# A change to a kernel

A Trainium2 kernel in raw Bass. Each change is traced through the code before it is run; then its result is given, and at the end why.

## The inputs

From the reference program:

~~~python
kernel_name = 'mk_xattn_seq_d4_seqx_r4_0947b1'
~~~

The reference program's inputs, by name, type and shape:

~~~text
x: float32 [4, 512, 256]
ctx_1024: float32 [4, 512, 256]
mask_BxSxS_ik0: int32 [4, 512, 512]
mask_BxSxS2_if1: int32 [4, 512, 512]
mask_BxSxS2_ik0: int32 [4, 512, 512]
L0_xattn_Wq1: float32 [16, 256, 16]
L0_xattn_Wk1: float32 [16, 256, 16]
L0_xattn_Wv1: float32 [16, 256, 16]
L0_xattn_Wq2: float32 [16, 256, 16]
L0_xattn_Wk2: float32 [16, 256, 16]
L0_xattn_Wv2: float32 [16, 256, 16]
L0_xattn_ln1_g: float32 [256]
L0_xattn_ln1_b: float32 [256]
L0_xattn_ln2_g: float32 [256]
L0_xattn_ln2_b: float32 [256]
L0_xattn_ln3_g: float32 [256]
L0_xattn_ln3_b: float32 [256]
L0_xattn_fc1_w: float32 [256, 256]
L0_xattn_fc1_b: float32 [256]
L0_xattn_fc2_w: float32 [256, 256]
L0_xattn_fc2_b: float32 [256]
L1_xattn_norm1_w: float32 [256]
L1_xattn_norm2_w: float32 [256]
L1_xattn_norm3_w: float32 [256]
L1_xattn_sa_wq: float32 [256, 256]
L1_xattn_sa_wk: float32 [256, 256]
L1_xattn_sa_wv: float32 [256, 256]
L1_xattn_sa_wo: float32 [256, 256]
L1_xattn_ca_wq: float32 [256, 256]
L1_xattn_ca_wk: float32 [256, 256]
L1_xattn_ca_wv: float32 [256, 256]
L1_xattn_ca_wo: float32 [256, 256]
L1_xattn_gate_w: float32 [8, 256]
L1_xattn_exp_w1: float32 [8, 1024, 256]
L1_xattn_exp_w2: float32 [8, 256, 1024]
L1_xattn_sh_w1: float32 [1024, 256]
L1_xattn_sh_w2: float32 [256, 1024]
L2_xattn_sa_wq: float32 [256, 256]
L2_xattn_sa_bq: float32 [256]
L2_xattn_sa_wk: float32 [256, 256]
L2_xattn_sa_bk: float32 [256]
L2_xattn_sa_wv: float32 [256, 256]
L2_xattn_sa_bv: float32 [256]
L2_xattn_sa_wo: float32 [256, 256]
L2_xattn_sa_bo: float32 [256]
L2_xattn_ca_wq: float32 [256, 256]
L2_xattn_ca_bq: float32 [256]
L2_xattn_ca_wk: float32 [256, 256]
L2_xattn_ca_bk: float32 [256]
L2_xattn_ca_wv: float32 [256, 256]
L2_xattn_ca_bv: float32 [256]
L2_xattn_ca_wo: float32 [256, 256]
L2_xattn_ca_bo: float32 [256]
L2_xattn_ff_w1: float32 [256, 1024]
L2_xattn_ff_b1: float32 [1024]
L2_xattn_ff_w2: float32 [1024, 256]
L2_xattn_ff_b2: float32 [256]
L2_xattn_ln1_g: float32 [256]
L2_xattn_ln1_b: float32 [256]
L2_xattn_ln2_g: float32 [256]
L2_xattn_ln2_b: float32 [256]
L2_xattn_ln3_g: float32 [256]
L2_xattn_ln3_b: float32 [256]
L3_xattn_Wq: float32 [256, 256]
L3_xattn_bq: float32 [256]
L3_xattn_Wk: float32 [256, 256]
L3_xattn_bk: float32 [256]
L3_xattn_Wv: float32 [256, 256]
L3_xattn_bv: float32 [256]
L3_xattn_gamma: float32 [256]
L3_xattn_beta: float32 [256]
~~~

## The kernel

This version passes the check below. Parts that the changes do not touch are left out, as marked.

~~~python
from contextlib import ExitStack
import concourse.bass as bass
from concourse import mybir
F32 = mybir.dt.float32
F32R = mybir.dt.float32r
BF16 = mybir.dt.bfloat16
I32 = mybir.dt.int32
U32 = mybir.dt.uint32
ALU = mybir.AluOpType
ACT = mybir.ActivationFunctionType
AX = mybir.AxisListType
B, S, D = 4, 512, 256
P = 128
KB = D // P
QT = S // P
NT = B * QT
E, HID = 8, 4 * D
HB = HID // P
SLOTS = 512
G = SLOTS // P
GS = 2 * G
# ... lines 22 to 25 left out
ROW_HIGH, ROW_PEN, ROW_LOW = 3, 7, 35
class Stage:
    def __init__(self, name, dk=16, causal=False, mask=None, length=False, kv="self", rms=False,
                 wo=False, bias=False, ln=True, eps=1e-5):
        self.name, self.dk, self.causal, self.mask, self.length = name, dk, causal, mask, length
        self.kv, self.rms, self.wo, self.bias, self.ln, self.eps = kv, rms, wo, bias, ln, eps
        self.heads = D // dk
        self.slot = 2 * dk
        self.per_group = P // self.slot
# ... lines 35 to 44 left out
ATT = [
    Stage("L0 self", causal=True, length=True),
    Stage("L0 cross", length=True, kv="mctx"),
# ... lines 48 to 51 left out
    Stage("L3", dk=32, causal=True, kv="ctx", bias=True, eps=1e-6),
]
SL = 2 * P
TILES = (2 * NT * P + E * (SL - 1)) // SL
HALVES = 2 * TILES
class Feed:
    def __init__(self, hb):
        self.hb = hb
        self.width = hb * P * 2 * KB
        self.chunks = self.width // S
        self.blocks = QT * hb
# ... lines 63 to 69 stand in the diff
        total = self.start = 1 if unit == 1 else 0
        for st in ORDER:
            self.base[st] = total
            total += (per.get(st, 0) * B + (after or {}).get(st, 0)) * unit
        self.total = total
    def at(self, st, b, k):
        b, off = b if isinstance(b, tuple) else (b, 0)
        per = self.per.get(st, 0) * self.unit
        return b * per + (self.base[st] + off * per + k * self.unit)
class Tally:
    def __init__(self, sem, unit=1):
        self.sem, self.unit, self.count, self.value = sem, unit, 0, {}
    def mark(self, *key):
        self.count += self.unit
        self.value[key] = self.count
    def at(self, *key):
        return self.sem, self.value.get(key, 0)
# ... lines 87 to 92 left out
    for qt in range(QT):
# ... lines 94 to 131 left out
        for st in stages:
# ... lines 133 to 159 left out
def build(nc, io, ctx):
    def sb(name, shape, dt):
        return ctx.enter_context(nc.sbuf_tensor(name, shape, dt))
    def sem(name):
        return ctx.enter_context(nc.semaphore(name))
    def signal(name, unit=1, after=None, **per):
# ... lines 166 to 170 left out
        return Signal(sem(name), out, unit, after)
    def tally(name, unit=1):
        return Tally(sem(name), unit)
    att = {f"a{n}": s for n, s in enumerate(ATT)}
    X = sb("X", [P, NT, D], F32)
# ... lines 176 to 178 left out
    raw = sb("raw", [P, 2 * KB * HID], F32)
    wcolf = sb("wcolf", [P, HB], F32)
    wrowf = sb("wrowf", [P, 3, D], F32)
    y = sb("y", [P, 2, D], F32)
    xh = sb("xh", [P, 2, D], F32)
    junk = sb("junk", [P, D], F32)
    identf = sb("identf", [P, P], F32)
# ... lines 186 to 202 left out
    SB = [ctx.enter_context(nc.psum_tensor(f"scores{n}", [P, 2, S], F32)) for n in range(2)]
    RB = [ctx.enter_context(nc.psum_tensor(f"ring{n}", [P, S], F32)) for n in range(3)]
    OB = ctx.enter_context(nc.psum_tensor("outputs", [P, S], F32))
    RING = [SB[n // 2][:, n % 2, :] for n in range(4)]
    OUTS = [RB[0], RB[1], OB, RB[2]]
# ... lines 208 to 213 left out
    c_blank = sem("c_blank")
    c_fixed = sem("c_fixed")
    c_static = sem("c_static")
# ... lines 217 to 233 left out
    c_kv = tally("c_kv", 16)
# ... lines 235 to 249 left out
    def counted(name, f):
        return Signal(sem(name), {}, 1, {st: f(FEED[st]) for st in FEED})
    token_blocks = {st: QT * KB for st in FEED}
    c_raw = sem("c_raw")
    c_rawb = sem("c_rawb")
    c_turned = Signal(sem("c_turned"), {}, 1, token_blocks)
    c_thigh = Signal(sem("c_thigh"), {}, 1, token_blocks)
    c_tlow = Signal(sem("c_tlow"), {}, 1, token_blocks)
    c_whigh = counted("c_whigh", lambda f: f.chunks)
    c_wlow = counted("c_wlow", lambda f: f.chunks)
# ... lines 260 to 262 left out
    c_h = counted("c_h", lambda f: NT)
    c_hD = counted("c_hD", lambda f: NT)
# ... lines 265 to 299 left out
    m_sum = [sem(f"m_sum{b}") for b in range(B)]
# ... lines 301 to 306 left out
    def wait_x(eng, st, b):
        before = ORDER[ORDER.index(st) - 1]
        if st == "a0":
            eng.wait_ge(*((c_x0, 16) if type(b) is int and b == 0 else (c_x, 16)))
        elif before == "moe":
            eng.wait_ge(m_x, b + 1)
        elif before in FEED:
            eng.wait_ge(c_xout.sem, c_xout.at(before, b, QT))
        else:
            eng.wait_ge(*x_done[before, b, QT - 1])
# ... lines 317 to 329 left out
    def moments(dve, st, b, qt):
        r = qt % 2
        dve.drain()
        dve.bn_stats(bn[:, r, :], y[:, r, :])
        dve.drain()
        dve.bn_aggr(mv[:, r, :], bn[:, r, :]).then_inc(c_var.sem, 1)
    def centre(dve, st, b, qt):
        r = qt % 2
        dve.wait_ge(c_rstd.sem, c_rstd.at(st, b, qt + 1))
# ... lines 339 to 344 stand in the diff
            return
        hb = D // P if st == "f0" else HB
# ... lines 347 to 377 stand in the diff
        if masked:
            ints = sb("ints", [P, QT, D], F32)
            maski = ints[:, :, :].rearrange("p q d -> p (q d)").bitcast(I32).rearrange("p (q n) -> p q n", q=2)
# ... lines 381 to 384 left out
        if length:
            cn = ints
            tables = swapped[0:8, :].rearrange("p (t k n) -> p t k n", t=2, k=KB)
            pen, energy = tables[:, 0, :, :].bitcast(F32R), tables[:, 1, :, :]
            amax = sb("amax", [P, 2, QT], F32)
# ... lines 390 to 398 stand in the diff
            if kind == "S":
                for e in range(2):
                    ring["S", j, n, e] = len(turns)
                    turns.append((c_rD, ("S", j, n, e)))
            elif kind in RINGED:
                ring[kind, j, n] = len(turns)
                by = "D" if kind == "V" and att[units[j][0]].bias else RINGED[kind][n]
# ... lines 406 to 411 left out
        def fresh(j):
            m = j // 4
            return length and not att[units[m][0]].length and att[units[m - 1][0]].length
        def stack_transfers(j):
            return 9 if att[units[j // 4][0]].length or fresh(j) else 7
# ... lines 417 to 484 left out
        def _(sp):
            def weights(n):
                k = n % 2
                sp.dma_start(wt[:, k, :, :], io[f"w{n}"]).then_inc(c_w[k], 16)
                sp.dma_start(wcol[:, k, :], io[f"col{n}"]).then_inc(c_w[k], 16)
                sp.dma_start(wrow[:, k, :, :], io[f"row{n}"]).then_inc(c_w[k], 16)
            def same(src, count):
                return src.unsqueeze(1).to_broadcast([src.shape[0], count, src.shape[1]])
            def stack(j):
# ... lines 494 to 505 left out
                sp.dma_start(stacks[ROW_HIGH:P:32, 2 * u:2 * u + 2, 0, :].bitcast(F32),
                             same(fixed[0:4, 0, :], 2)).then_inc(done, 16)
# ... lines 508 to 517 left out
            def minimum_rows(j):
# ... lines 519 to 521 left out
                for t in range(2):
                    sp.dma_start(stacks[ROW_HIGH:P:32, 2 * u + t, 0, :].bitcast(F32),
                                 mrow[4 * t:4 * t + 4, j % 2, :].bitcast(F32)).then_inc(done, 16)
            if first:
                tokens = io["x"].rearrange("b (q p) d -> p (b q) d", p=P)
                sp.dma_start(X[:, 0:QT, :], tokens[:, 0:QT, :]).then_inc(c_x0, 16)
                sp.dma_start(identf[:, :], io["identf"]).then_inc(c_first, 16)
                weights(0)
                for dst, name in ((identb, "identb"), (causal, "causal"), (iota, "iota"), (gw, "gw"),
                                  (iota8, "iota8"), (norm3, "norm3")):
                    sp.dma_start(dst[(slice(None),) * len(dst.shape)], io[name]).then_inc(c_const, 16)
                sp.dma_start(X[:, QT:NT, :], tokens[:, QT:NT, :]).then_inc(c_x, 16)
                weights(1)
# ... lines 535 to 548 stand in the diff
                if kind == "mrows":
# ... lines 550 to 555 stand in the diff
                if kind == "cnld":
                    _, b, _, _ = stage_of(j)
                    sp.wait_ge(*c_ring.at("c", j - 1, 1))
                    sp.dma_start(cn[:, :, :], io["ctx"][b:b + 1, :, :]
                                 .rearrange("o (q p) d -> p (o q) d", p=P)).then_inc(c_cn.sem, 16)
                if kind == "maskld":
                    _, b, a, _ = stage_of(j)
# ... lines 563 to 565 left out
                    sp.dma_start(maski[:, :, :], io[f"mask{a.mask}"][b:b + 1, n * 2 * P:(n + 1) * 2 * P, :]
# ... lines 567 to 574 left out
                if kind == "wload":
                    st, b, _, _ = stage_of(j)
                    before = ORDER[ORDER.index(st) - 1]
                    sp.wait_ge(*x_done[f"a{int(st[1:]) - 1}", B - 1, QT - 1])
                    weights(int(st[1:]) + 1)
                if kind == "rawload":
                    st, _, _, _ = stage_of(j)
                    if st == "a0":
                        sp.wait_ge(m_cleared, 32)
                    if st == "a2":
                        sp.wait_ge(*c_rD.at("fy", base + 7, QT - 1))
                    load_feed(sp, RAW[st])
                if kind == "ln" and last and n == QT - 1:
                    _, b, _, _ = stage_of(j)
                    for t in range(QT):
                        sp.wait_ge(*c_done.at(j, t))
                    sp.dma_start(io["out"][b:b + 1, :, :].rearrange("o (q p) d -> p (o q) d", p=P),
                                 X[:, b * QT:(b + 1) * QT, :]).then_inc(c_out.sem, 16)
            if last:
                sp.wait_ge(c_out.sem, c_out.count)
        @block.gpsimd
        def _(pool):
            def scale(n):
                a, k = ATT[n], n % 2
                wait_weights(pool, n)
                wq = wt[:, k, :, WQ:WK]
                pool.tensor_scalar(wq, wq, -a.dk ** -0.5, None, ALU.mult)
                pool.tensor_scalar(wcol[:, k, 0:KB], wcol[:, k, 0:KB], -a.dk ** -0.5, None, ALU.mult)
                pool.drain()
                pool.sem_inc(c_ready, 1)
            if first:
                for s in (c_rstd, c_xout):
                    pool.sem_inc(s.sem, s.start)
                pool.memset(raw[:, :], 0.0).then_inc(m_zero, 1)
                for eps, column in eps_of.items():
# ... lines 610 to 624 stand in the diff
                pool.wait_ge(*c_hi.at("q", j, blk))
                pool.wait_ge(*c_rD.at("q", j, blk))
                pool.wait_ge(*c_ring.at("len", j - 1, blk))
                pool.tensor_tensor(qz[:, blk, :, :], parts[:, blk, 1::-1, 0:1].bitcast(F32).to_broadcast([P, 2, 32]),
# ... lines 629 to 653 left out
            for kind, j, n in work:
# ... lines 655 to 658 left out
                if kind == "wscale":
                    st, _, _, _ = stage_of(j)
                    scale(int(st[1:]) + 1)
                if kind == "tokens":
                    st, b, a, _ = stage_of(j)
                    tiles = X[:, b * QT:(b + 1) * QT, :]
                    if a.rms:
# ... lines 666 to 668 left out
                        pool.tensor_tensor(xs[:, :, :], tiles, tiles, ALU.mult).then_inc(c_squares.sem, 1)
# ... lines 670 to 674 left out
                if kind == "norms":
                    st, b, a, _ = stage_of(j)
# ... lines 677 to 687 left out
                if kind in ("ln", "fl"):
# ... lines 689 to 691 left out
                    gamma, beta = (wrow[:, k, 2, :], wrow[:, k, 3, :]) if kind == "ln" else (wrowf[:, 1, :], wrowf[:, 2, :])
                    if kind == "fl" and j == base + 4 and n == 0:
# ... lines 694 to 700 left out
                    pool.tensor_tensor(xh[:, r, :], xh[:, r, :], gamma, ALU.mult)
                    pool.drain()
                    pool.tensor_tensor(tile(b, n), xh[:, r, :], beta, ALU.add).then_inc(c_done.sem, 1)
        @block.tensor
# ... lines 705 to 710 stand in the diff
            def key_scores(j, h):
                m, u = divmod(j, 4)
                _, _, a, _ = stage_of(m)
                kb, p = divmod(h, couples)
# ... lines 715 to 718 left out
                for e in range(2):
                    rows, g = a.place(u, 2 * p + e)
                    last = pe.matmul(scores_bank(j, h)[:, e, q0:S], K[rows, g, kb * P:(kb + 1) * P],
                                     Q[rows, g, q0:S], start=True, stop=not (a.causal or a.mask is not None))
                if not (a.causal or a.mask is not None):
                    last.then_inc(c_st.sem, 1)
            def key_penalties(j, h):
                m, u = divmod(j, 4)
                _, _, a, _ = stage_of(m)
                kb, _ = divmod(h, couples)
# ... lines 729 to 743 left out
            def query_scores(j, n):
                m, u = divmod(j, 4)
                _, _, a, _ = stage_of(m)
# ... lines 747 to 763 left out
            def outputs(j, kb):
                m, u = divmod(j, 4)
                _, _, a, _ = stage_of(m)
                q0 = a.since(kb)
                pe.wait_ge(*c_exp.at(j, (kb + 1) * couples - 1))
                if kb == 0:
                    pe.wait_ge(*c_oT.at(j - 1))
                    if u == 0:
                        given = c_rD if a.bias else c_rA
                        pe.wait_ge(*given.at("V", m, 1))
# ... lines 774 to 782 left out
            for kind, j, n in work:
# ... lines 784 to 817 left out
                if kind in ("q", "k"):
# ... lines 819 to 822 left out
                    if n == 0 and kind == "k" and a.kv == "ctx":
                        pe.wait_ge(*c_kv.at(j))
# ... lines 825 to 858 left out
                if kind == "fh":
                    if n == 0:
                        pe.wait_ge(c_raw, 16)
# ... lines 862 to 888 left out
        def _(act):
# ... lines 890 to 892 left out
            for kind, j, n in work:
                if kind == "exp":
                    m, u = divmod(j, 4)
                    _, _, a, _ = stage_of(m)
# ... lines 897 to 899 left out
                    if p == 0:
                        act.wait_ge(*c_pv.at(*divmod(4 * j + kb - 2, 4)))
                    act.activation(probT[:, kb % 2, 2 * p:2 * p + 2, q0:S], scores_bank(j, n)[:, :, q0:S], ACT.Exp,
                                   bias=0.0, scale=-1.0).then_inc(c_exp.sem, 1)
# ... lines 904 to 909 left out
                if kind == "m":
                    act.wait_ge(*c_ring.at("m", j, 0))
                    act.wait_ge(*c_mrows[j % 2].at(j - 2))
                    act.activation(mrow[:, j % 2, :], bank("m", j, 0)[0:8, :], ACT.Copy).then_inc(c_rA.sem, 1)
                if kind == "len":
                    act.wait_ge(*c_ring.at("len", j, n))
                    act.wait_ge(*c_pen.at(j - 1, n))
                    act.activation(energy[:, n, :], bank("len", j, n)[0:8, :], ACT.Copy).then_inc(c_rA.sem, 1)
                if kind == "fx" and n == 0:
                    act.wait_ge(*c_ring.at("fx", j, 0))
                    act.activation(x2T[:, 0, :], bank("fx", j, 0)[:, :], ACT.Copy).then_inc(c_rA.sem, 1)
# ... lines 921 to 929 left out
                if kind == "x" and n == 0:
                    act.wait_ge(*c_ring.at("x", j, 0))
                    if a.rms:
                        act.wait_ge(c_ready, int(st[1:]) + 1)
                        act.activation(xT[:, 0, :], bank("x", j, 0)[:, :], ACT.Identity, bias=0.0,
                                       scale=wcol[:, k, 4:5]).then_inc(c_rA.sem, 1)
                    else:
                        act.activation(xT[:, 0, :], bank("x", j, 0)[:, :], ACT.Copy).then_inc(c_rA.sem, 1)
                if kind == "c" and n == 0:
                    act.wait_ge(*c_ring.at("c", j, 0))
                    act.activation(kvT[:, 0, :], bank("c", j, 0)[:, :], ACT.Copy).then_inc(c_rA.sem, 1)
                if kind in ("q", "k"):
# ... lines 942 to 948 left out
                    act.activation(parts[:, n, high[kind], :], bank(kind, j, n)[:, :], ACT.Identity,
                                   bias=wcol[:, k, col:col + 1], scale=1.0).then_inc(c_hi.sem, 1)
                if kind == "V" and not a.bias:
                    if j == base and n == 0:
                        act.wait_ge(c_blank, number + 1)
                    act.wait_ge(*c_ring.at("V", j, n))
# ... lines 955 to 958 left out
                if kind == "mT":
                    act.wait_ge(*c_ring.at("mT", j, n))
                    act.activation(maskT[:, j % 2, n, :], bank("mT", j, n)[:, :], ACT.Copy).then_inc(c_rA.sem, 1)
                if kind == "ot":
                    act.wait_ge(*c_ring.at("ot", j, n))
                    act.wait_ge(*c_ring.at("y", j, n - 2))
                    act.activation(oTn[:, n % 2, :, :].rearrange("p k n -> p (k n)"), bank("ot", j, n)[:, 0:D],
                                   ACT.Copy).then_inc(c_rA.sem, 1)
        @block.vector
        def _(dve):
# ... lines 969 to 983 left out
            for kind, j, n in work:
                if kind == "S":
                    m, u = divmod(j, 4)
                    _, _, a, _ = stage_of(m)
# ... lines 988 to 1001 left out
                if kind == "split":
# ... lines 1003 to 1007 left out
                    dve.scalar_tensor_tensor(out=mx[:, j % 2, :, 1:8:apart], in0=negm[:, j % 3, :, :], scalar=-1.0,
                                             in1=mx[:, j % 2, :, 0:8:apart].bitcast(F32), op0=ALU.mult,
                                             op1=ALU.subtract).then_inc(c_split.sem, 1)
# ... lines 1011 to 1034 left out
                if kind == "c" and n == 1:
                    dve.wait_ge(*c_ring.at("c", j, 1))
                    dve.tensor_copy(kvT[:, 1, :], bank("c", j, 1)[:, :]).then_inc(c_rD.sem, 1)
                if kind in ("q", "k"):
# ... lines 1039 to 1042 left out
                    dve.scalar_tensor_tensor(
                        out=parts[:, n, low[kind], :], in0=bank(kind, j, n)[:, :],
                        scalar=wcol[:, k, col:col + 1], in1=parts[:, n, high[kind], :].bitcast(F32),
                        op0=ALU.add, op1=ALU.subtract).then_inc(c_rD.sem, 1)
                if kind == "V" and a.bias:
                    if j == base and n == 0:
                        dve.wait_ge(c_blank, number + 1)
                    dve.wait_ge(*c_ring.at("V", j, n))
                    dve.tensor_tensor(V[:, j % 2, 2 * n:2 * n + 2, :].rearrange("p t (h s) -> p t h s", s=slot)
# ... lines 1052 to 1054 left out
                                      .to_broadcast([P, 2, heads, a.dk]), ALU.add).then_inc(c_rD.sem, 1)
                if kind == "on":
# ... lines 1057 to 1068 left out
                    else:
                        dve.tensor_tensor(given, view[:, :, 0:a.dk], share, ALU.mult).then_inc(c_rD.sem, 1)
# ... lines 1071 to 1074 left out
                if kind == "y":
# ... lines 1076 to 1079 left out
                    else:
                        dve.tensor_tensor(junk[:, :], out, wrow[:, k, 1, :], ALU.add).then_inc(c_rD.sem, 1)
# ... lines 1082 to 1084 left out
                if kind == "fx" and n == 1:
                    dve.wait_ge(*c_ring.at("fx", j, 1))
                    dve.tensor_copy(x2T[:, 1, :], bank("fx", j, 1)[:, :]).then_inc(c_rD.sem, 1)
                if kind == "fy":
# ... lines 1089 to 1091 left out
                    dve.tensor_tensor(junk[:, :], bank("fy", j, n)[:, 0:D], wrowf[:, 0, :], ALU.add)\
                        .then_inc(c_rD.sem, 1)
                    dve.drain()
                    dve.scalar_tensor_tensor(out=y[:, n % 2, :], in0=junk[:, :],
# ... lines 1096 to 1098 left out
                if kind in ("ln", "fl"):
                    r = n % 2
                    key = (j,) if kind == "ln" else ("f0", j)
                    dve.wait_ge(*c_root.at(*key, n))
# ... lines 1103 to 1109 stand in the diff
            return mem.enter_context(nc.sbuf_tensor(f"{name}_{st}", shape, dt))
        tokens = sb("tokens", [P, 2, KB, B * S], F32R)
# ... lines 1112 to 1118 stand in the diff
        def w2(part, n):
            c = KB * f.hb * P + n * D
# ... lines 1121 to 1129 stand in the diff
                    deviation(pool, st, n // QT, n % QT, 1e-5)
                if n >= 1:
# ... lines 1132 to 1155 stand in the diff
                            last = pe.matmul(bank, w1(a, kb, n), tokens[:, c, kb, unit * S:(unit + 1) * S],
                                             start=(kb == 0 and (a, c) == PARTS[0]),
                                             stop=(kb == KB - 1 and (a, c) == PARTS[-1]))
                    last.then_inc(c_hid.sem, 1)
# ... lines 1160 to 1171 stand in the diff
                            last.then_inc(c_h.sem, 1)
# ... lines 1173 to 1187 stand in the diff
                act.wait_ge(c_low.sem, c_low.at(st, 0, max(m - 1, 0)))
                for dst in (hidden[:, m % 4, 0, :], whole[:, m % 2, :]):
                    last = act.activation(dst, RING[m % 4], ACT.Relu, bias=wcolf[:, n:n + 1], scale=1.0)
# ... lines 1191 to 1230 stand in the diff
        UNITS = QT * HB
        SHARED = UNITS
        STEPS = SHARED + 4 * TILES
        def sb(name, shape, dt):
            return mem.enter_context(nc.sbuf_tensor(f"{name}_moe", shape, dt))
        tokens = sb("tokens", [P, 2, KB, B * S], F32R)
        weights = sb("weights", [P, 2, 2, W], F32R)
        whole = sb("whole", [P, 2, S], F32)
        hidden = sb("hidden", [P, 4, 2, S], F32R)
        area = sb("area", [P, NT * D], F32)
        rowsT = sb("rowsT", [P, 2, 2, KB, SL], F32R)
        gwp = sb("gwp", [P, KB, 2, E], F32R)
        topi = sb("topi", [P, NT, E], U32)
        gap = sb("gap", [P, 2, NT], F32)
        gate = sb("gate", [P, 2, NT], F32)
        token_no = sb("token_no", [P, NT], F32)
# ... lines 1247 to 1268 left out
        block = mem.enter_context(nc.Block())
        OHW = 2 * HALVES + P
        GATHERED, SCALED = 2 * QT * D, 3 * QT * D
        def xs(b):
# ... lines 1273 to 1303 left out
        def _(sp):
            for b in range(B):
                sp.wait_ge(m_xs, b + 1)
                sp.dma_start(spread_rows[b * QT * P:(b + 1) * QT * P, :].rearrange("(q p) d -> p q d", p=P), xs(b))\
                    .then_inc(m_store, 16)
            sp.wait_ge(m_tiles, 1)
            for i in range(TILES):
                e = sp.value_load(expert_i[0:1, i:i + 1], min_val=0, max_val=E)
                for c in range(4):
                    sp.wait_ge(m_wlow, 4 * i + c + 1)
                    sp.dma_start(raw[:, quarter(c)], io["moew"][bass.ds(e, 1), :, quarter(c)]
                                 .rearrange("o p n -> (o p) n")).then_inc(m_raw[c], 16)
            sp.wait_ge(m_scatter, 32 * TILES)
            for b in range(B):
                sp.dma_start(xs(b), total[b * QT * P:(b + 1) * QT * P, :].rearrange("(q p) d -> p q d", p=P))\
                    .then_inc(m_sum[b], 16)
        @block.gpsimd
        def _(pool):
# ... lines 1322 to 1368 left out
        def _(pe):
# ... lines 1370 to 1381 left out
            def first_layer(s):
# ... lines 1383 to 1392 left out
                if i < 0:
                    unit, n = divmod(q, HB)
# ... lines 1395 to 1408 left out
            def second_layer(s):
                i, q = step(s)
                pe.wait_ge(m_low, s + 1)
                if i < 0:
                    unit, n = divmod(q, HB)
                    for t in range(QT):
                        if n == 0 and unit:
                            pe.wait_ge(m_added, (unit - 1) * QT + t + 1)
# ... lines 1417 to 1454 left out
            def inverses(k):
                pe.wait_ge(m_onehot, k + 1)
                _, _, lane, pair = onehot(k)
# ... lines 1458 to 1489 left out
        def _(act):
# ... lines 1491 to 1497 left out
            def scale_out(i):
# ... lines 1499 to 1501 left out
                for j in range(2):
                    last = act.activation(scaled(i, j), tile_out(i, j), ACT.Identity, bias=0.0,
                                          scale=slot_gate[:, 2 * i + j:2 * i + j + 1])
# ... lines 1505 to 1508 left out
            for j in range(QT * KB):
# ... lines 1510 to 1516 left out
                act.activation(tokens[:, 0, kb, b * S:(b + 1) * S], RING[j % 4], ACT.Identity, bias=0.0,
                               scale=norm3[:, kb:kb + 1]).then_inc(m_thigh, 1)
            act.wait_ge(m_gap, 1)
            act.activation(gap[:, 1, :], gap[:, 0, :], ACT.Exp).then_inc(m_gate, 1)
            for s in range(STEPS):
# ... lines 1522 to 1528 left out
                if 0 <= nxt < TILES:
                    whigh(nxt, at)
                    if at == ROWS_AT:
                        act.wait_ge(m_rows, nxt + 1)
                        for kb in range(KB):
                            act.activation(rowsT[:, nxt % 2, 0, kb, :], TURN[:, kb * SL:(kb + 1) * SL], ACT.Identity,
                                           bias=0.0, scale=norm3[:, kb:kb + 1]).then_inc(m_rowhigh, 1)
# ... lines 1536 to 1539 left out
        def _(dve):
# ... lines 1541 to 1553 left out
            def add(unit):
                for t in range(QT):
                    n = unit * QT + t
                    dve.wait_ge(m_unit, n + 1)
                    dve.tensor_tensor(X[:, n, :], unit_out(t), X[:, n, :], ALU.add).then_inc(m_added, 1)
            def best():
# ... lines 1560 to 1568 left out
                dve.tensor_tensor(gap[:, 0, :], top[:, :, 1], top[:, :, 0], ALU.subtract).then_inc(m_gap, 1)
# ... lines 1570 to 1629 left out
            def onehots(k):
                c, n = divmod(k * QT, NT)
                number, weight, lane, _ = onehot(k)
# ... lines 1633 to 1685 left out
            wait_x(dve, "moe", B - 1)
# ... lines 1687 to 1700 left out
            for s in range(STEPS):
                dve.wait_ge(m_high, s + 1)
                dve.tensor_tensor(hidden[:, s % 4, 1, :], whole[:, s % 2, :],
                                  hidden[:, s % 4, 0, :].bitcast(F32), ALU.subtract).then_inc(m_low, 1)
                nxt, at = divmod(s - SHARED + 4, 4)
                if 0 <= nxt < TILES:
                    wlow(nxt, at)
                    if at == ROWS_AT:
                        dve.wait_ge(m_rowhigh, (nxt + 1) * KB)
                        for kb in range(KB):
                            dve.scalar_tensor_tensor(
                                out=rowsT[:, nxt % 2, 1, kb, :], in0=TURN[:, kb * SL:(kb + 1) * SL],
                                scalar=norm3[:, kb:kb + 1], in1=rowsT[:, nxt % 2, 0, kb, :].bitcast(F32),
                                op0=ALU.mult, op1=ALU.subtract).then_inc(m_rowlow, 1)
# ... lines 1715 to 1717 left out
                if u >= 0 and u % HB == 0 and u // HB < QT:
                    add(u // HB)
            for b in range(B):
# ... lines 1721 to 1734 stand in the diff
    import concourse.bacc as bacc
    from concourse.bass_utils import run_bass_kernel_spmd
    v = {name: np.asarray(a) for name, a in inputs.items()}
    def rows(w):
        return w.reshape(-1, P, w.shape[-1]).transpose(1, 0, 2)
# ... lines 1740 to 1766 left out
    for st, w1, b1, w2, b2, g, be in (
            ("f0", v[L0 + "fc1_w"].T, v[L0 + "fc1_b"], v[L0 + "fc2_w"].T, v[L0 + "fc2_b"],
             v[L0 + "ln3_g"], v[L0 + "ln3_b"]),
            ("f2", v[L2 + "ff_w1"], v[L2 + "ff_b1"], v[L2 + "ff_w2"], v[L2 + "ff_b2"],
             v[L2 + "ln3_g"], v[L2 + "ln3_b"])):
# ... lines 1772 to 1787 left out
    for dk in (16, 32):
# ... lines 1789 to 1793 left out
    io = {name: nc.dram_tensor(f"in_{name}", a.shape, mybir.dt.from_np(a.dtype), kind="ExternalInput").ap()
          for name, a in arrays.items()}
    io["out"] = nc.dram_tensor("out", (B, S, D), F32, kind="ExternalOutput").ap()
# ... lines 1797 to 1800 left out
~~~

## The check

Each version is built for the chip and then run in the instruction-level simulator with its race detector on. The run must end, and the outputs must be finite and agree with the reference within bounds. A version can fail by a data race, a semaphore race, a deadlock, NaN or inf, wrong values, a read of memory that it has not written, or a refusal by the build. The simulator fills memory that was never written with NaN and refuses most reads of bytes that still belong to an earlier tile. The race detector takes semaphore waits and drains, with what follows from them, as order. Queue order serves between TensorE's matmuls and transposes, except in the row-tile case below; on another engine it does not order a compute instruction's write after an earlier compute instruction's read, whatever the distance. It also counts as data races, when nothing orders them, two engines on one PSUM bank and 32-partition quadrant, reads included; two matmuls from different row tiles of one tiling mode into one bank and quadrant; and two Pool instructions in which different Q7 cores both read or both write the same 16 partitions, the cores being counted from each operand's start partition. A wait on an engine's compute instruction covers its earlier compute instructions. Most reads of SBUF or PSUM bytes last written under another tensor's name are refused, padding included.

## Change 1, to the kernel above

~~~diff
--- before.py
+++ after.py
@@ -63,7 +63,7 @@
         self.ahead = 2
 FEED = {"f2": Feed(HB)}
 ORDER = ["a0", "a1", "f0", "a2", "a3", "moe", "a4", "a5", "f2", "a6"]
-BLOCKS = [["a0", "a1", "a2", "a3"], ["moe"], ["a4", "a5"], ["f2"], ["a6"]]
+BLOCKS = [["a0", "a1", "a2", "a3"], ["moe"], ["a4", "a5"], ["f2", "a6"]]
 class Signal:
     def __init__(self, sem, per, unit=1, after=None):
         self.sem, self.per, self.unit, self.base = sem, per, unit, {}
@@ -339,6 +339,11 @@
         dve.wait_ge(c_xout.sem, c_xout.at(st, b, max(qt - 1, 0)))
         dve.tensor_scalar(xh[:, r, :], y[:, r, :], mv[:, r, 0:1], rstd[:, r, :], ALU.subtract,
                           ALU.mult).then_inc(c_xh.sem, 1)
+    def blank_values(pool, V, a):
+        pool.memset(V[:, :, :, :], 0.0)
+        pool.drain()
+        pool.memset(V[:, :, :, :].rearrange("p n t (h s) -> p (n t h) s", s=a.slot)[:, :, a.dk:a.dk + 1], 1.0)\
+            .then_inc(c_blank, 1)
     def load_feed(sp, st):
         if st == "moe":
             sp.dma_start(raw[:, :], io["moew"][E:E + 1, :, :].rearrange("o p n -> (o p) n")).then_inc(c_raw, 16)
@@ -347,31 +352,38 @@
         sp.dma_start(wcolf[:, 0:hb], io[f"{st}col"]).then_inc(c_rawb, 16)
         sp.dma_start(wrowf[:, :, :], io[f"{st}row"]).then_inc(c_rawb, 16)
         sp.dma_start(raw[:, 0:hb * P * 2 * KB], io[f"{st}w"]).then_inc(c_raw, 16)
-    def attention_block(mem, stages):
+    held = {}
+    def attention_block(mem, stages, block=None, kept=None):
         def sb(name, shape, dt):
             return mem.enter_context(nc.sbuf_tensor(f"{name}_{stages[0]}", shape, dt))
-        base = sum(B * len(s) for s in BLOCKS[:BLOCKS.index(stages)] if s[0][0] == "a")
+        def hold(name, shape, dt):
+            if name not in held:
+                held[name] = (kept or mem).enter_context(nc.sbuf_tensor(f"{name}_{stages[0]}", shape, dt))
+            return held[name]
+        follows = block is not None
+        base = B * int(stages[0][1:])
         units = {base + n: unit for n, unit in enumerate((st, b) for st in stages for b in range(B))}
         a0 = att[stages[0]]
         heads, slot, group, couples, halves = a0.heads, a0.slot, a0.per_group, a0.couples, a0.halves
         first, last = stages[0] == ORDER[0], stages[-1] == ORDER[-1]
         length = any(att[st].length for st in stages)
         masked = any(att[st].mask is not None for st in stages)
-        number = sum(s[0][0] == "a" for s in BLOCKS[:BLOCKS.index(stages)])
-        xs = sb("xs", [P, QT, D], F32)
+        number = {"a0": 0, "a4": 1, "a6": 2}[stages[0]]
+        kvT = hold("kvT", [P, KB, S], F32)
+        stacks = hold("stacks", [P, GS, 2, S], F32R)
+        narrow = hold("narrow", [64, 2, S], F32R)
+        V = hold("V", [P, 2, QT, SLOTS], F32)
+        if not follows:
+            xs = sb("xs", [P, QT, D], F32)
         xT = sb("xT", [P, KB, S], F32)
-        kvT = sb("kvT", [P, KB, S], F32)
         parts = sb("parts", [P, KB, 4, S], F32R)
+        probT = sb("probT", [P, 2, a0.per_group, S], F32)
+        oT = sb("oT", [P, G, S], F32)
         high, low = {"q": 1, "k": 2}, {"q": 0, "k": 3}
-        stacks = sb("stacks", [P, GS, 2, S], F32R)
         Q, K = stacks[:, :, 0, :], stacks[:, :, 1, :]
-        narrow = sb("narrow", [64, 2, S], F32R)
         mrow, fixed = narrow[0:8, :, :], narrow[32:64, :, :].bitcast(F32)
         negm = sb("negm", [P, 3, QT, group], F32)
         mx = sb("mx", [P, 2, QT, 32], F32R)
-        V = sb("V", [P, 2, QT, SLOTS], F32)
-        probT = sb("probT", [P, 2, group, S], F32)
-        oT = sb("oT", [P, G, S], F32)
         o = sb("o", [P, 2, D], F32)
         oTn = sb("oTn", [P, 2, KB, P], F32)
         rinv = sb("rinv", [P, heads, 1], F32)
@@ -390,9 +402,11 @@
             qz = sb("qz", [P, KB, 2, 32], F32R)
             iota = sb("iota", [16, S], F32)
             lens = sb("lens", [8, KB, 4], F32)
-        x2T = xs[:, :, :].rearrange("p q d -> p (q d)").rearrange("p (k n) -> p k n", k=KB)
-        hT = [o[:, :, :].rearrange("p r d -> p (r d)"), oTn[:, :, :, :].rearrange("p r k n -> p (r k n)")]
-        block = mem.enter_context(nc.Block())
+        if masked:
+            x2T = xs[:, :, :].rearrange("p q d -> p (q d)").rearrange("p (k n) -> p k n", k=KB)
+            hT = [o[:, :, :].rearrange("p r d -> p (r d)"), oTn[:, :, :, :].rearrange("p r k n -> p (r k n)")]
+        if not follows:
+            block = mem.enter_context(nc.Block())
         work = list(schedule(stages, base))
         ring, turns = {}, []
         for kind, j, n in work:
@@ -535,14 +549,16 @@
                 sp.wait_ge(m_zero, 1)
                 sp.dma_start(total[0:NT * P, :].rearrange("(p n) d -> p (n d)", p=P), raw[:, :]).then_inc(m_cleared, 16)
                 sp.dma_start(total[NT * P:(NT + 2) * P, :].rearrange("(p n) d -> p (n d)", p=P), raw[:, 0:2 * D])                    .then_inc(m_cleared, 16)
-            sp.wait_ge(c_fixed, number + 1)
-            sp.dma_start(stacks[ROW_HIGH:P:4, :, :, :].rearrange("p g a n -> p (g a) n").bitcast(F32),
-                         same(fixed[0:32, 0, :], 2 * GS)).then_inc(c_static, 16)
-            sp.wait_ge(c_static, 48 * number + 16)
-            sp.dma_start(stacks[ROW_HIGH:P:32, :, 1, :].bitcast(F32), same(fixed[0:4, 1, :], GS)).then_inc(c_static, 16)
-            sp.dma_start(stacks[ROW_PEN:P:64, :, 0, :].bitcast(F32),
-                         same(fixed[0:2, 1 if length else 0, :], GS)).then_inc(c_static, 16)
-            sp.wait_ge(c_static, 48 * (number + 1))
+            if not follows:
+                sp.wait_ge(c_fixed, number + 1)
+                sp.dma_start(stacks[ROW_HIGH:P:4, :, :, :].rearrange("p g a n -> p (g a) n").bitcast(F32),
+                             same(fixed[0:32, 0, :], 2 * GS)).then_inc(c_static, 16)
+                sp.wait_ge(c_static, 48 * number + 16)
+                sp.dma_start(stacks[ROW_HIGH:P:32, :, 1, :].bitcast(F32), same(fixed[0:4, 1, :], GS))\
+                    .then_inc(c_static, 16)
+                sp.dma_start(stacks[ROW_PEN:P:64, :, 0, :].bitcast(F32),
+                             same(fixed[0:2, 1 if length else 0, :], GS)).then_inc(c_static, 16)
+                sp.wait_ge(c_static, 48 * (number + 1))
             for kind, j, n in work:
                 if kind == "stack":
                     stack(j)
@@ -550,6 +566,8 @@
                     minimum_rows(j)
                 if kind == "kvld":
                     _, b, _, _ = stage_of(j)
+                    if follows and j == base:
+                        continue
                     sp.wait_ge(*c_ring.at("V", j - 1, 1))
                     sp.dma_start(kvT[:, :, :], io["ctxT"][b:b + 1, :, :, :]
                                  .rearrange("o p k n -> (o p) k n")).then_inc(c_kv.sem, 16)
@@ -610,15 +628,13 @@
                     pool.memset(column, eps)
                 pool.memset(minus_half[:, :], -0.5)
                 pool.drain()
-            pool.memset(fixed[:, 0, :], 0.0)
-            pool.memset(fixed[:, 1, :], 1.0).then_inc(c_fixed, 1)
-            pool.drain()
-            if first:
-                scale(0)
-            pool.memset(V[:, :, :, :], 0.0)
-            pool.drain()
-            pool.memset(V[:, :, :, :].rearrange("p n t (h s) -> p (n t h) s", s=slot)[:, :, a0.dk:a0.dk + 1], 1.0)\
-                .then_inc(c_blank, 1)
+            if not follows:
+                pool.memset(fixed[:, 0, :], 0.0)
+                pool.memset(fixed[:, 1, :], 1.0).then_inc(c_fixed, 1)
+                pool.drain()
+                if first:
+                    scale(0)
+                blank_values(pool, V, a0)
             def first_query(j, blk):
                 if j == 0 and blk == 0:
                     pool.wait_ge(c_selz, 1)
@@ -705,6 +721,8 @@
         def _(pe):
             def bank_free(*key):
                 n = ring[key]
+                if n < 3 and follows:
+                    pe.wait_ge(c_hD.sem, c_hD.at("f2", 0, NT - QT + (1, 2, 4)[n]))
                 if n >= 3:
                     given, before = turns[n - 3]
                     pe.wait_ge(*given.at(*before))
@@ -1103,7 +1121,7 @@
                     dve.wait_ge(*c_done.at(*key, n - 2))
                     dve.tensor_scalar(xh[:, r, :], y[:, r, :], mv[:, r, 0:1], rstd[:, r, :], ALU.subtract,
                                       ALU.mult).then_inc(c_centred.sem, 1)
-    def feed_block(mem, stages):
+    def feed_block(mem, stages, block):
         st = stages[0]
         f = FEED[st]
         def sb(name, shape, dt):
@@ -1112,7 +1130,11 @@
         weights = sb("weights", [P, 2, 2 * KB * HID], F32R)
         whole = sb("whole", [P, 2, S], F32)
         hidden = sb("hidden", [P, 4, 2, S], F32R)
-        block = mem.enter_context(nc.Block())
+        def out(unit, t):
+            return OUTS[t][:, unit % 2 * D:unit % 2 * D + D]
+        def turned(j):
+            return RING[j % 4] if j < 2 or j >= 6 else OUTS[j - 2][:, :]
+        order = [0, 1, 6, 7, 2, 3, 4, 5]
         def w1(part, kb, n):
             c = kb * f.hb * P + n * P
             return weights[:, part, c:c + P]
@@ -1121,9 +1143,16 @@
             return weights[:, part, c:c + D]
         def chunk(q):
             return slice(q * S, (q + 1) * S)
+        def split_at(n):
+            return range(0, f.chunks // 2) if n == 1 else range(f.chunks // 2 + n - 4, f.chunks // 2 + n - 3) if n >= 4 else ()
         landed = 48
+        @block.sync
+        def _(sp):
+            sp.dma_start(held["kvT"][:, :, :], io["ctxT"][0:1, :, :, :].rearrange("o p k n -> (o p) k n"))\
+                .then_inc(c_kv.sem, 16)
         @block.gpsimd
         def _(pool):
+            blank_values(pool, held["V"], att["a6"])
             pool.wait_ge(c_rawb, 64)
             for n in range(NT + 1):
                 if n < NT:
@@ -1132,24 +1161,22 @@
                     gain(pool, st, (n - 1) // QT, (n - 1) % QT, wrowf[:, 1, :], wrowf[:, 2, :])
         @block.tensor
         def _(pe):
-            for b in range(B):
-                for kb in range(KB):
-                    j = b * KB + kb
-                    if j == 0:
-                        wait_x(pe, st, B - 1)
-                    if j >= 4:
-                        pe.wait_ge(c_tlow.sem, c_tlow.at(st, 0, j - 3))
-                    for qt in range(QT):
-                        last = pe.transpose(RING[j % 4][:, qt * P:(qt + 1) * P],
-                                            X[:, b * QT + qt, kb * P:(kb + 1) * P], identf[:, :])
-                    last.then_inc(c_turned.sem, 1)
-            pe.wait_ge(c_tlow.sem, c_tlow.at(st, 0, QT * KB))
+            for j in order:
+                b, kb = divmod(j, KB)
+                wait_x(pe, st, b)
+                for qt in range(QT):
+                    last = pe.transpose(turned(j)[:, qt * P:(qt + 1) * P], X[:, b * QT + qt, kb * P:(kb + 1) * P],
+                                        identf[:, :])
+                last.then_inc(c_turned.sem, 1)
             for m in range(f.blocks + f.ahead):
                 if m < f.blocks:
                     unit, n = m // f.hb, m % f.hb
                     bank = RING[m % 4]
                     if m == 0:
-                        pe.wait_ge(c_wlow.sem, c_wlow.at(st, 0, f.chunks))
+                        pe.wait_ge(c_tlow.sem, c_tlow.at(st, 0, 2))
+                        pe.wait_ge(c_wlow.sem, c_wlow.at(st, 0, f.chunks // 2))
+                    if m == 2:
+                        pe.wait_ge(c_tlow.sem, c_tlow.at(st, 0, 4))
                     pe.wait_ge(c_high.sem, c_high.at(st, 0, max(m - 3, 0)))
                     for kb in range(KB):
                         for a, c in PARTS:
@@ -1160,12 +1187,15 @@
                 i = m - f.ahead
                 if i >= 0:
                     unit, n = i // f.hb, i % f.hb
+                    if i == 0:
+                        pe.wait_ge(c_tlow.sem, c_tlow.at(st, 0, QT * KB))
+                        pe.wait_ge(c_wlow.sem, c_wlow.at(st, 0, f.chunks))
                     pe.wait_ge(c_low.sem, c_low.at(st, 0, i + 1))
                     for t in range(QT):
-                        if n == 0:
-                            pe.wait_ge(c_hD.sem, c_hD.at(st, 0, max(unit - 1, 0) * QT + (t + 1 if unit else 0)))
+                        if n == 0 and unit >= 2:
+                            pe.wait_ge(c_hD.sem, c_hD.at(st, 0, (unit - 2) * QT + t + 1))
                         for a, c in PARTS:
-                            last = pe.matmul(OUTS[t][:, 0:D], hidden[:, i % 4, a, t * P:(t + 1) * P],
+                            last = pe.matmul(out(unit, t), hidden[:, i % 4, a, t * P:(t + 1) * P],
                                              w2(c, n), start=(n == 0 and (a, c) == PARTS[0]),
                                              stop=(n == f.hb - 1 and (a, c) == PARTS[-1]))
                         if n == f.hb - 1:
@@ -1173,15 +1203,13 @@
         @block.scalar
         def _(act):
             act.wait_ge(c_rawb, 64)
-            wait_x(act, st, B - 1)
-            for j in range(QT * KB):
+            act.wait_ge(c_raw, landed)
+            for n, j in enumerate(order):
                 b, kb = j // KB, j % KB
-                if j == 0:
-                    act.wait_ge(c_raw, landed)
-                if j < f.chunks:
-                    act.activation(weights[:, 0, chunk(j)], raw[:, chunk(j)], ACT.Copy).then_inc(c_whigh.sem, 1)
-                act.wait_ge(c_turned.sem, c_turned.at(st, 0, j + 1))
-                act.activation(tokens[:, 0, kb, b * S:(b + 1) * S], RING[j % 4], ACT.Copy).then_inc(c_thigh.sem, 1)
+                act.wait_ge(c_turned.sem, c_turned.at(st, 0, n + 1))
+                act.activation(tokens[:, 0, kb, b * S:(b + 1) * S], turned(j), ACT.Copy).then_inc(c_thigh.sem, 1)
+                for q in split_at(n):
+                    act.activation(weights[:, 0, chunk(q)], raw[:, chunk(q)], ACT.Copy).then_inc(c_whigh.sem, 1)
             for m in range(f.blocks):
                 n = m % f.hb
                 act.wait_ge(c_hid.sem, c_hid.at(st, 0, m + 1))
@@ -1191,40 +1219,38 @@
                 last.then_inc(c_high.sem, 1)
         @block.vector
         def _(dve):
-            def add(unit):
-                for t in range(QT):
-                    n = unit * QT + t
-                    dve.wait_ge(c_h.sem, c_h.at(st, 0, unit * QT + t + 1))
-                    dve.tensor_tensor(junk[:, :], OUTS[t][:, 0:D], wrowf[:, 0, :], ALU.add).then_inc(c_hD.sem, 1)
-                    dve.drain()
-                    dve.tensor_tensor(y[:, t % 2, :], junk[:, :], X[:, n, :], ALU.add)
-                    moments(dve, st, unit, t)
-                    if n >= 1:
-                        centre(dve, st, (n - 1) // QT, (n - 1) % QT)
-                if unit == QT - 1:
-                    centre(dve, st, unit, QT - 1)
+            def add(unit, t):
+                n = unit * QT + t
+                dve.wait_ge(c_h.sem, c_h.at(st, 0, n + 1))
+                dve.tensor_tensor(junk[:, :], out(unit, t), wrowf[:, 0, :], ALU.add).then_inc(c_hD.sem, 1)
+                dve.drain()
+                dve.tensor_tensor(y[:, t % 2, :], junk[:, :], X[:, n, :], ALU.add)
+                moments(dve, st, unit, t)
+                if n >= 1:
+                    centre(dve, st, (n - 1) // QT, (n - 1) % QT)
             dve.wait_ge(c_rawb, 64)
-            wait_x(dve, st, B - 1)
-            for j in range(QT * KB):
+            for n, j in enumerate(order):
                 b, kb = j // KB, j % KB
-                dve.wait_ge(c_thigh.sem, c_thigh.at(st, 0, j + 1))
+                dve.wait_ge(c_thigh.sem, c_thigh.at(st, 0, n + 1))
                 dve.scalar_tensor_tensor(
-                    out=tokens[:, 1, kb, b * S:(b + 1) * S], in0=RING[j % 4],
+                    out=tokens[:, 1, kb, b * S:(b + 1) * S], in0=turned(j),
                     scalar=1.0, in1=tokens[:, 0, kb, b * S:(b + 1) * S].bitcast(F32),
                     op0=ALU.mult, op1=ALU.subtract).then_inc(c_tlow.sem, 1)
-                if j < f.chunks:
-                    dve.wait_ge(c_whigh.sem, c_whigh.at(st, 0, j + 1))
-                    dve.tensor_tensor(weights[:, 1, chunk(j)], raw[:, chunk(j)],
-                                      weights[:, 0, chunk(j)].bitcast(F32), ALU.subtract)\
+                for q in split_at(n):
+                    dve.wait_ge(c_whigh.sem, c_whigh.at(st, 0, q + 1))
+                    dve.tensor_tensor(weights[:, 1, chunk(q)], raw[:, chunk(q)],
+                                      weights[:, 0, chunk(q)].bitcast(F32), ALU.subtract)\
                         .then_inc(c_wlow.sem, 1)
             for m in range(f.blocks):
                 dve.wait_ge(c_high.sem, c_high.at(st, 0, m + 1))
                 dve.tensor_tensor(hidden[:, m % 4, 1, :], whole[:, m % 2, :],
                                   hidden[:, m % 4, 0, :].bitcast(F32), ALU.subtract).then_inc(c_low.sem, 1)
-                i = m - f.ahead + 1
-                if i >= f.hb and i % f.hb == 0:
-                    add(i // f.hb - 1)
-            add(QT - 1)
+                unit, t = divmod(m - f.ahead + 1, f.hb)
+                if unit >= 1 and t < QT:
+                    add(unit - 1, t)
+            for t in range(QT):
+                add(QT - 1, t)
+            centre(dve, st, QT - 1, QT - 1)
     def routed_block(mem):
         W = 2 * KB * HID
         QW = W // 4
@@ -1721,14 +1747,19 @@
                 dve.wait_ge(m_sum[b], 16)
                 dve.tensor_tensor(X[:, b * QT:(b + 1) * QT, :], X[:, b * QT:(b + 1) * QT, :], xs(b), ALU.add)\
                     .then_inc(m_x, 1)
-    for stages in BLOCKS:
+    with ExitStack() as mem:
+        attention_block(mem, BLOCKS[0])
+    held.clear()
+    with ExitStack() as mem:
+        routed_block(mem)
+    with ExitStack() as kept:
         with ExitStack() as mem:
-            if stages[0] in FEED:
-                feed_block(mem, stages)
-            elif stages[0] == "moe":
-                routed_block(mem)
-            else:
-                attention_block(mem, stages)
+            attention_block(mem, BLOCKS[2], kept=kept)
+        block = kept.enter_context(nc.Block())
+        with ExitStack() as mem:
+            feed_block(mem, BLOCKS[3][0:1], block)
+        with ExitStack() as mem:
+            attention_block(mem, BLOCKS[3][1:], block)
 def kernel(**inputs):
     import ml_dtypes
     import numpy as np
~~~

### Trace

1. Hunks in order.
- `BLOCKS` joins `f2` and `a6`.
- New `blank_values`: two memsets of `V`, increments `c_blank`.
- `attention_block`: `hold` keeps `kvT`, `stacks`, `narrow`, `V` across a4/a5, f2, a6; `base`, `number` recomputed; no `xs` for a6.
- `x2T`, `hT` only if `masked`; block reused if `follows`.
- SP: `c_static` loads and the first `kvld` skipped for a6.
- Pool: `fixed` memsets and blanking skipped for a6.
- `bank_free`: waits on `c_hD` for turns 0 to 2.
- `feed_block`: `out`, `turned`, `order`, `split_at`; new `kvT` load; blanking of `V`.
- PE, ACT, DVE of f2: reordered, `wait_x` removed on ACT and DVE, `add` per tile.
- Driver: f2 and a6 share one `nc.Block()`, each under its own `ExitStack`.

2. Constants. `base` for a4 is 16, for a6 24; the old sum gave 4·4 = 16 and 16 + 8 = 24. `number` stays 0, 1, 2. `c_blank` reaches 3 through the feed's `blank_values`, meeting `wait_ge(c_blank, number + 1)`. `x2T` now needs `masked` in the first block; stages a2 and a3 are left out.

3. Chunks. `width` = 8·128·2·2 = 4096, `chunks` = 8, `blocks` = 32. `split_at(1)` gives 0..3; n = 4 gives `range(4, 5)`, up to n = 7 giving chunk 7. All eight come in rising order, so `q + 1` counts hold. `w1` reads columns 0..2047, chunks 0..3, matching `f.chunks // 2` at m = 0. `w2` starts at 2048, covered by the wait for 8 at i = 0.

4. Transpose banks. j = 0, 1, 6, 7 go to `RING[0]`, `RING[1]`, `RING[2]`, `RING[3]`; j = 2..5 go to `OUTS[0..3]`. Eight banks, so the removed `j - 3` wait is not needed. ACT reads after `c_turned` n + 1, DVE after `c_thigh` n + 1. ACT meanwhile moves to another bank.
- m = 0, 1 overwrite `RING[0]`, `RING[1]` after `c_tlow` 2 (j = 0, 1 done) and read unit 0 tokens, the same j.
- m = 2 waits for `c_tlow` 4 (j = 6, 7), then writes `RING[2]`.
- Also at m = 2, i = 0 waits for `c_tlow` 8 before the first write to `OUTS`.
These are ordered.

5. Cycle at the start? DVE reaches `c_tlow` 2 at n = 1, `c_wlow` 4 just after, and 8 at n = 7. ACT's token loop needs only transposes, `c_rawb` and `c_raw`; all transposes precede the matmuls on PE. No cycle forms.

6. Accumulation flags with `out(unit, t)`. Unit 1 uses columns 256..511 of `OUTS[t]`, with `start` at n = 0. The Trainium skill, PSUM — Partial Sum Buffer, states that a first matmul clears the written bits of the bank but not the data. Unit 0's group ends at i = 7, before i = 8 starts, so its sum survives.

7. Does the DVE read of unit 0 share a bank with PE writes of unit 1? `OUTS[0]` is `RB[0]`, `[P, S]` fp32, 2 KiB per partition: one bank. Both halves lie in it.
- Removed: `if n == 0: pe.wait_ge(c_hD.sem, ... max(unit - 1, 0) * QT + (t + 1 if unit else 0))`. For unit 1, t = 0 it required `c_hD` 1, the DVE read of that bank finished.
- New: `if n == 0 and unit >= 2`. Unit 1 has no `c_hD` wait at all.
- DVE: `divmod(m - f.ahead + 1, f.hb)` gives (1, 0) at m = 9, (1, 1) at m = 10, up to (1, 3) at m = 12. So `add(0, 0)` is issued after the subtraction that brings `c_low` to 10. It waits for `c_h` 1, raised at i = 7, and reads `OUTS[0][:, 0:256]` on all 128 partitions.

8. PE writes of unit 1 against that read.
- i = 8 (PE trip m = 10) writes `OUTS[0][:, 256:512]` after `c_low` 9, raised by DVE at m = 8, before `add(0, 0)`. So the write is not ordered after the read.
- Is the read ordered after the write? Before `add(0, 0)` DVE waits for `c_high` 10, which follows `c_hid` 10, raised by the first layer of PE trip m = 9. It also waits for `c_h` 1, from the second layer of trip m = 9. Neither covers trip m = 10.
- i = 9 waits for `c_low` 10, again raised before the read. Its first layer (m = 11) waits for `c_high` 8 only. Also unordered.
- Only i = 10, with `c_low` 11 raised at m = 10, comes after `add(0, 0)`.
So TensorE writes of i = 8 and 9 and a VectorE read touch bank `RB[0]`, all four quadrants, with no order between them. The same skill page states that different columns of one bank and quadrant still collide, and the check counts it as a data race.

9. Later trips. `add(0, 1)` at m = 10 reads `RB[1]`; i = 9 writes it in trip m = 11, while DVE has seen only `c_hid` 11 (first layer of trip m = 10). Unordered too. For unit 2, the wait `(unit - 2) * QT + t + 1` = t + 1 covers unit 0's read of the same half, not unit 1's read of the other half at DVE m = 17..20. Unit 3 repeats it against unit 2. The final four `add(QT - 1, t)` have no f2 writer left.

10. `bank_free` for a6. Waits are `c_hD` 13, 14, 16 for `RB[0]`, `RB[1]`, `RB[2]`, which are `OUTS[0]`, `OUTS[1]`, `OUTS[3]`: t = 0, 1, 3 of unit 3. The counts match, if `bank` maps turn n to `RB[n]`; those lines are left out. `c_hD` 16 also covers `OB`.

11. New `kvT` load and `V` blanking. Both stand at the head of a new block, after the a4/a5 block. No explicit wait precedes them, as with the old blanking at a block's head; block-exit ordering is not printed. The `c_kv` marking lines are left out; the skipped load is replaced by one increment of 16, so the total is unchanged.

12. Reuse of SBUF by a6. `tokens`, `weights`, `whole`, `hidden` are freed and a6's tensors may take those bytes with no block boundary between. a6's first transposes follow `wait_x` on `c_xout` per batch, lines partly left out. A possible second race, later in the program than step 8.

13. Held static rows. a6 has dk = 32 and reuses `stacks` rows written for a4; `place` and `stack` are left out, so values cannot be judged.

14. Space. f2 holds `tokens` 2·2·2048·4 = 32 KiB, `weights` 32 KiB, `whole` 4 KiB, `hidden` 16 KiB: 84 KiB. Held: `kvT` 4, `stacks` 8·2·512·4 = 32, `narrow` 4, `V` 2·4·512·4 = 16: 56 KiB. Printed globals: `X` 16, `raw` 16, about 9 more. Sum about 181 KiB, against about 208; the weight buffers are left out, so the total cannot be closed.

15. Forecast. The bank conflict of step 8 lacks an ordering on every schedule and comes from printed lines; it is met in f2, before anything in a6. A refusal for space or for the shared block would come earlier but rests on unseen lines. The a6 reuse race is later and only possible. The expected failure is a data race on `RB[0]` between unit 1's matmuls and `add(0, 0)`.

Verdict before the run: it fails with a data race (chance of passing: 4 in 100).

### Result

The version failed with a data race.

~~~text
PsumBankConflict: PSUM bank conflict (core 0): DVE READ(ring0) and the earlier PE WRITE(ring0) both use PSUM bank 4, partitions 0-31, and nothing orders them: the earlier instruction is PE instruction #12402 and engine DVE is only synchronized with PE instructions through #12384.
Prior Instruction I-31558 :  PE Matmult out=[dt.float32@ring0_set+256:[[512, 128], [1, 256]]] in=[dt.float32r@weights_f2_set+6144:[[8192, 128], [1, 256]], dt.float32r@hidden_f2_set:[[4096, 128], [1, 128]]] start_tensor_calc=False stop_tensor_calc=False tile_size=(128, 128) tile_position=(0, 0) 
Current Instruction I-32234 : DVE TensorTensor wait:S[c_h]>=2 out=[dt.float32@junk_set:[[256, 128], [1, 256]]] in=[dt.float32@ring0_set:[[512, 128], [1, 256]], dt.float32@wrowf_set:[[768, 128], [1, 256]]] op=AluOpType.add  update:S[c_hD]++1
~~~

## Trying a fix

Step 8 found it: DVE, synchronized through PE #12384, reads ring0 at `c_h` >= 2 (start 1 plus 1) while #12402 writes ring0+256. Halves of one bank cannot serve two units with nothing ordering them. Two tiles per bank give each unit its own pair; starts, waits and step 9's cases need pair granularity.

~~~diff
--- before.py
+++ after.py
@@ -1132,5 +1132,5 @@
         hidden = sb("hidden", [P, 4, 2, S], F32R)
         def out(unit, t):
-            return OUTS[t][:, unit % 2 * D:unit % 2 * D + D]
+            return OUTS[unit % 2 * 2 + t // 2][:, t % 2 * D:t % 2 * D + D]
         def turned(j):
             return RING[j % 4] if j < 2 or j >= 6 else OUTS[j - 2][:, :]
@@ -1194,8 +1194,8 @@
                     for t in range(QT):
                         if n == 0 and unit >= 2:
-                            pe.wait_ge(c_hD.sem, c_hD.at(st, 0, (unit - 2) * QT + t + 1))
+                            pe.wait_ge(c_hD.sem, c_hD.at(st, 0, (unit - 2) * QT + t // 2 * 2 + 2))
                         for a, c in PARTS:
                             last = pe.matmul(out(unit, t), hidden[:, i % 4, a, t * P:(t + 1) * P],
-                                             w2(c, n), start=(n == 0 and (a, c) == PARTS[0]),
+                                             w2(c, n), start=(n == 0 and t % 2 == 0 and (a, c) == PARTS[0]),
                                              stop=(n == f.hb - 1 and (a, c) == PARTS[-1]))
                         if n == f.hb - 1:
@@ -1222,5 +1222,5 @@
             def add(unit, t):
                 n = unit * QT + t
-                dve.wait_ge(c_h.sem, c_h.at(st, 0, n + 1))
+                dve.wait_ge(c_h.sem, c_h.at(st, 0, n // 2 * 2 + 2))
                 dve.tensor_tensor(junk[:, :], out(unit, t), wrowf[:, 0, :], ALU.add).then_inc(c_hD.sem, 1)
                 dve.drain()
~~~

Even units use `OUTS[0]` and `OUTS[1]`, odd units `OUTS[2]` and `OUTS[3]`. Reads wait for both tiles of a bank, reuse two units later waits for both reads, and only the even tile's start clears the bits, so the odd tile first overwrites. No cycle forms, and the counts in `bank_free` still cover the last reads. The risk is a hidden fault in a6: its reuse of f2's SBUF bytes, or rows and lines left out. Chance of passing: 70 in 100.

The patched version stopped with an error in the simulator.

~~~text
RuntimeError: I-31539: start=False matmul into ring0 outside an open accumulation group in that PSUM bank (none started, already stopped, or the data belongs to another group): missing start=True?
~~~

### A second try, on top of the first

The first fault is gone, but its patch fell short: it joined two tiles under one start and left a stop for each. The message names a `start=False` matmul into ring0 with no open group. I-31539 stands 19 before the old I-31558, unit 1's second matmul of i = 8. Counting back over that one and the one before it, the first layer's six matmuls for `KB` = 2 (`PARTS` likely has three pairs), nine for t = 3, 2 and 1, and a few waits gives t = 1 at i = 7. Just before it, t = 0 issued its last part with stop true, because n is `f.hb - 1`. That closed the bank's group while t = 1 still had its last three parts to add. The first write of t = 1, at i = 0, was accepted. So one group per bank needs one stop, on the odd tile's last part; the same slip holds for t = 2 and 3.

~~~diff
--- before.py
+++ after.py
@@ -1198,5 +1198,5 @@
                             last = pe.matmul(out(unit, t), hidden[:, i % 4, a, t * P:(t + 1) * P],
                                              w2(c, n), start=(n == 0 and t % 2 == 0 and (a, c) == PARTS[0]),
-                                             stop=(n == f.hb - 1 and (a, c) == PARTS[-1]))
+                                             stop=(n == f.hb - 1 and t % 2 == 1 and (a, c) == PARTS[-1]))
                         if n == f.hb - 1:
                             last.then_inc(c_h.sem, 1)
~~~

Each bank's group now opens at the even tile's first part and closes at the odd tile's last, after every part of both. `c_h` still rises once per tile, and DVE waits for the even count of the pair, so both reads follow the stop. No wait or size changes. What remains is a fault in a6 that neither run reached: f2's freed bytes, the reused rows, or a left-out line. Chance of passing: 75 in 100.

The patched version passed the check.

The run confirms that one start and one stop per bank pass; the patched version was not run on a chip. It cures the race: consecutive units use different banks. An even tile's read now waits for its odd partner too, so that overlap is given up. The second try's "unit 1's second matmul" does not fit the numbers. If `PARTS` has three pairs, then from #12384, the last part of t = 0 at i = 7, nine matmuls for t = 1 to 3, six of the first layer and three more give #12402, so I-31558 is the third. With the two printed waits, I-31539 is then the first part of t = 1 at i = 7, as the try concluded. Restoring the old wait instead also needs regrouped `add` calls, or PE and DVE deadlock.

## Why change 1 failed

The old `c_hD` wait at `n == 0` held unit 1's matmuls until `add` had read the bank. The rule comes from the Trainium skill, PSUM — Partial Sum Buffer: two engines on one bank and quadrant collide even at disjoint columns, with status 1004 and mostly wrong data for the reader. On a chip the fault would show when the two accesses overlap in time (not run).

The second error was brought in by the first try. Tiles that share a bank and quadrant and stay open together form one accumulation group here. Its first matmul alone carries the start, since a second start clears the first tile's written bits, and the simulator wants the stop on the group's last matmul. The same page states that the stop flag has no observable effect on trn2 hardware; there the start decides.

The trace in hindsight. The forecast was right, and step 8 decided it. Step 9's later conflicts were not run by themselves; giving consecutive units different bank pairs removes them as well. The build succeeded, which settles the space and shared-block doubts. Steps 10 to 13 rested partly on left-out lines. The patches leave a6's reuse of SBUF (step 12) and the held `stacks` rows (step 13) unchanged, and the patched version passes in the simulator.

To carry over. When a change double-buffers a matmul output by splitting the columns of a PSUM tensor and relaxes the wait for its evacuation, compute whether both halves lie in one 2 KiB bank; if they do, the VectorE read of one half and TensorE's writes to the other must still be ordered, whichever comes first, or the two buffers must move to different banks. Tiles whose sums are open together in one bank and quadrant can then take no more than one start, on the first matmul issued there, and for this simulator a single stop, on the last; groups that follow one another each keep their own.
